# A change to a kernel

A Trainium2 kernel in Tile. Each change is traced through the code before it is run; then its result is given, and at the end why.

## The inputs

From the reference program:

~~~python
kernel_name = 'mk_seq_postln_d2_jaxref_r8_2a2c57'
~~~

The reference program's inputs, by name, type and shape:

~~~text
L0_attn_hidden_size: float32 [4, 256, 512]
L0_attn_Wq_c: float32 [192, 512]
L0_attn_bq_c: float32 [192]
L0_attn_Wq_up: float32 [6144, 192]
L0_attn_bq_up: float32 [6144]
L0_attn_Wkv_c: float32 [128, 512]
L0_attn_bkv_c: float32 [128]
L0_attn_Wkv_up: float32 [8192, 64]
L0_attn_bkv_up: float32 [8192]
L0_attn_Wo: float32 [512, 128]
L0_attn_bo: float32 [512]
L0_ffn_gate_wq: int32 [1376, 512]
L0_ffn_up_wq: int32 [1376, 512]
L0_ffn_down_wq: int32 [512, 1376]
L0_ffn_gate_scale: float32 [1376]
L0_ffn_up_scale: float32 [1376]
L0_ffn_down_scale: float32 [512]
L1_attn_wq: float32 [512, 6144]
L1_attn_wkv: float32 [512, 8256]
L1_attn_wo: float32 [4096, 512]
L1_ffn_W: float32 [512, 512]
L1_ffn_b: float32 [512]
L1_ffn_Wq: float32 [256, 512]
L1_ffn_Wk: float32 [256, 512]
L1_ffn_A: float32 [8, 16, 512]
L1_ffn_Bm: float32 [8, 512, 16]
~~~

## The kernel

This version passes the check below. Parts that the changes do not touch are left out, as marked.

~~~python
import math
from contextlib import ExitStack, contextmanager
import concourse.bass as bass
import concourse.tile as tile
from concourse import mybir
from concourse._compat import with_exitstack
from concourse.masks import make_identity
F32 = mybir.dt.float32
I32 = mybir.dt.int32
AF = mybir.ActivationFunctionType
ALU = mybir.AluOpType
AX = mybir.AxisListType
PSUM = bass.MemoryType.PSUM
P = 128
B, S, D = 4, 256, 512
N = B * S
NT = N // P
DC = D // P
NH = 32
GH = 4
NG = NH // GH
DN, DR, DV = 128, 64, 128
RQ, RKV = 192, 64
I = 1376
NI = -(-I // P)
NI2 = NI // 2
IL = I - 2 * NI2 * P
IW = [2 * P] * NI2 + [IL]
E, DK, R = 8, 32, 16
EPS = 1e-5
NEG = -1e30
QSCALE = 1.0 / math.sqrt(DN + DR)
@with_exitstack
def tile_decoder2(ctx: ExitStack, tc: tile.TileContext, a: dict, out: bass.AP):
    nc = tc.nc
    const = ctx.enter_context(tc.tile_pool(name="const", bufs=1))
    small = ctx.enter_context(tc.tile_pool(name="small", bufs=4))
    ps = {}
    @contextmanager
    def banks(name, **bufs):
        with tc.tile_pool(name=name, bufs=1, space=PSUM) as pool:
            ps["pool"], ps["bufs"] = pool, bufs
            yield
    def bank(tag, shape=(P, 512)):
        return ps["pool"].tile(list(shape), F32, tag=tag, name=f"ps_{tag}", bufs=ps["bufs"][tag])
    def wload(tag, shape, src):
        t = wts.tile(shape, F32, tag=tag, name=f"w_{tag}")
        nc.sync.dma_start(out=t, in_=src)
        return t
    def mm(o, pairs):
        for i, (l, r) in enumerate(pairs):
            nc.tensor.matmul(o, l, r, start=(i == 0), stop=(i == len(pairs) - 1))
    ident = const.tile([P, P], F32, name="ident")
    make_identity(nc, ident)
    mask = const.tile([P, 2, P], F32, name="mask")
# ... lines 56 to 60 left out
    dram = ctx.enter_context(tc.tile_pool(name="dram", bufs=1, space=bass.MemoryType.DRAM))
    xd = dram.tile([P, NT, D], F32, name="xd")
    attd = [dram.tile([P, GH, N], F32, name=f"attd{g}") for g in range(NG)]
    NV = NG // 2
    qd = [[dram.tile([P, 7, n, DN], F32, name=f"qd{n}_{g}") for n in (4, 3)] for g in range(NG)]
    vw = [[dram.tile([P, 7, 2, n, DV], F32, name=f"vw{n}_{g}") for n in (4, 3)] for g in range(NV)]
    vd = [dram.tile([P, NT, GH * DV], F32, name=f"vd{g}") for g in range(NG)]
    x = const.tile([P, NT, D], F32, name="x")
    xT = const.tile([P, DC, N], F32, name="xT")
    gsc = const.tile([P, NI], F32, name="gsc")
    usc = const.tile([P, NI], F32, name="usc")
    def layernorm(t, scalar=False):
        xt = x[:, t, :]
        if scalar:
            sq = small.tile([P, D], F32, name="sq", bufs=1)
            s1 = small.tile([P, 1], F32, name="s1")
            nc.scalar.activation(sq, xt, AF.Copy, accum_out=s1)
            nmean = small.tile([P, 1], F32, name="nmean")
            nc.vector.tensor_scalar(nmean, s1, -1.0 / D, None, ALU.mult)
            s2 = small.tile([P, 1], F32, name="s2")
            nc.scalar.activation(sq, xt, AF.Square, bias=nmean, accum_out=s2)
            ve = small.tile([P, 1], F32, name="ve")
            nc.vector.tensor_scalar(ve, s2, 1.0 / D, EPS, ALU.mult, ALU.add)
            sd = small.tile([P, 1], F32, name="sd")
            nc.scalar.activation(sd, ve, AF.Sqrt)
            rs = small.tile([P, 1], F32, name="rs")
            nc.vector.reciprocal(rs, sd)
            nmr = small.tile([P, 1], F32, name="nmr")
# ... lines 89 to 91 left out
        st = small.tile([P, 6], F32, name="st")
        nc.vector.bn_stats(st, xt)
        mv = small.tile([P, 2], F32, name="mv")
        nc.vector.bn_aggr(mv, st)
        ve = small.tile([P, 1], F32, name="ve")
        nc.vector.tensor_scalar(ve, mv[:, 1:2], EPS, None, ALU.add)
        sd = small.tile([P, 1], F32, name="sd")
        nc.scalar.activation(sd, ve, AF.Sqrt)
        rs = small.tile([P, 1], F32, name="rs")
        nc.vector.reciprocal(rs, sd)
        nc.vector.tensor_scalar(xt, xt, mv[:, 0:1], rs, ALU.subtract, ALU.mult)
    def turned(t, copy=nc.vector.tensor_copy):
        tp = bank("t", (P, DC, P))
        for d in range(DC):
            nc.tensor.transpose(tp[:, d, :], x[:, t, d * P:(d + 1) * P], ident)
        copy(xT[:, :, t * P:(t + 1) * P], tp)
    cmb = ctx.enter_context(tc.tile_pool(name="cmb", bufs=2))
    def combinations(eng, c, l11, l12, l21, l22):
        s2, s3, s4 = c
        eng.tensor_tensor(s3, l11, l21, ALU.subtract)
        eng.tensor_tensor(l21, l21, l22, ALU.add)
        eng.tensor_tensor(s2, l21, l11, ALU.subtract)
        eng.tensor_tensor(s4, l12, s2, ALU.subtract)
        return (l11, s2, l12, s3, l21, l22, s4)
    def thirds(c):
        return [c[:, i] for i in range(3)]
    def left(w, c):
        n = GH * DN // 2
        return combinations(nc.gpsimd, c, w[:, 0:2, :n], w[:, 2:4, :n], w[:, 0:2, n:], w[:, 2:4, n:])
    def inner_left(b, c):
        return combinations(nc.gpsimd, c, b[:, 0, :DN], b[:, 1, :DN], b[:, 0, DN:], b[:, 1, DN:])
    OUTER = ((2, 0), (1, 4), (3, 6), (5,))
    NP = NH // 2
    FP = 2
    ps0 = ExitStack()
    ps0.enter_context(banks("ps0", p=2, s=3, t=2, o=1))
    with tc.tile_pool(name="l0", bufs=1) as l0, tc.tile_pool(name="l0b", bufs=2) as l0b:
        wkn = l0.tile([P, NH, RKV + 1], F32, name="wkn")
        wma = l0.tile([P, P + 1, NH], F32, name="wma")
        wmb = l0.tile([P, P + 1, NP], F32, name="wmb")
        wmc = l0.tile([P, NP, 2], F32, name="wmc")
        qb = l0.tile([P, NH], F32, name="qb")
        bqn = l0.tile([P, NH], F32, name="bqn")
        wqc = l0.tile([P, DC, 2 * P], F32, name="wqc")
        wkvc = l0.tile([P, DC, DR + RKV], F32, name="wkvc")
        cb = l0.tile([P, 3], F32, name="cb")
        wvl = l0.tile([P, NP, DV], F32, name="wvl")
        bv = l0.tile([P, NH], F32, name="bv")
        wo0 = l0.tile([P, D], F32, name="wo0")
        bo = l0.tile([P, D], F32, name="bo")
        qcT = l0.tile([P, 2, N], F32, name="qcT")
        kT = l0.tile([P, N], F32, name="kT")
        cN = l0.tile([P, NT, RKV], F32, name="cN")
        def load_qn(g):
            t = l0b.tile([P, GH, RQ], F32, tag="wqn", name="wqn", bufs=NG)
            nc.sync.dma_start(out=t, in_=a["wqn"][:, g * GH:(g + 1) * GH, :])
            return t
        for c in range(DC):
            nc.scalar.dma_start(out=wqc[:, c, :], in_=a["wqc"][:, c, :])
            nc.scalar.dma_start(out=wkvc[:, c, :], in_=a["wkvc"][:, c, :])
# ... lines 152 to 171 left out
        same = l0b.tile([P, P], F32, tag="pT0", name="same")
        nc.gpsimd.memset(same, QSCALE)
        outs = [(bank("pst"[m]), hf, m) for hf in range(2) for m in range(3)]
        for c in range(DC):
            for pj, hf, m in outs:
                lhs = wkvc[:, c, :] if m == 2 else wqc[:, c, m * P:(m + 1) * P]
                nc.tensor.matmul(pj, lhs, xT[:, c, bass.ts(hf, 512)], start=(c == 0), stop=(c == DC - 1))
        for pj, hf, m in outs:
            cols = bass.ts(hf, 512)
# ... lines 181 to 198 left out
        bc = l0.tile([P, NH], F32, name="bc")
        def bias(h0, h1):
            n = h1 - h0
            wb = l0b.tile([P, n, RKV + 1], F32, tag="pT1", name="wb")
# ... lines 203 to 207 left out
            own = l0b.tile([P, n, RKV], F32, tag="pr", name="own", bufs=3)
# ... lines 209 to 223 left out
        def q_units(j):
# ... lines 225 to 228 left out
            def upper(hf):
                for n, h in enumerate(heads):
                    if hf == 0:
                        qh[h] = l0b.tile([P, N], F32, tag=f"qh{n}", name=f"qh{h}")
                    acc[n] = bank("p")
                    nc.tensor.matmul(
                        acc[n], wma[:, 1:, h], qcT[:, 0, bass.ts(hf, 512)], start=True, stop=False,
                    )
            def lower(hf):
                cols = bass.ts(hf, 512)
                for n, h in enumerate(heads):
                    half = slice(n * RKV, (n + 1) * RKV)
                    nc.tensor.matmul(
                        acc[n], wmb[half, 1:, j], qcT[half, 1, cols], start=False, stop=True,
                    )
                for n, h in enumerate(heads):
                    nc.scalar.activation(
                        qh[h][:, cols], acc[n], AF.Identity, bias=qb[:, h:h + 1], scale=QSCALE
                    )
# ... lines 248 to 250 left out
        beta = l0.tile([P, NT, NH], F32, name="beta")
        bT = l0b.tile([P, N], F32, tag="pc", name="bT", bufs=2 * FP)
# ... lines 253 to 266 left out
        oacc = l0.tile([P, N], F32, name="oacc")
        def scores0(j, b):
# ... lines 269 to 275 left out
            nmx = small.tile([P, 2, 2], F32, name="nmx")
# ... lines 277 to 279 left out
            nmb = small.tile([P, 2, 2], F32, name="nmb")
            nc.vector.tensor_tensor(nmb, nmx, be, ALU.subtract)
            bias = small.tile([P, 2, 2], F32, name="ebias")
            nc.vector.tensor_tensor(bias, nmb, be, ALU.add)
            pr = l0b.tile([P, 2, 2, S], F32, tag="pr", name="pr", bufs=3)
            sm = small.tile([P, 2, 2], F32, name="sm")
# ... lines 286 to 292 left out
        def softmax0(pr, sm):
            rc = small.tile([P, 2, 2], F32, name="rc")
            for i in range(2):
                nc.vector.reciprocal(rc[:, i, :], sm[:, i, :])
                for qt in range(2):
                    prs = pr[:, i, qt, :]
                    if i and qt:
                        nc.scalar.activation(prs, prs, AF.Copy, scale=rc[:, i, qt:qt + 1])
                    else:
                        nc.vector.tensor_scalar(prs, prs, rc[:, i, qt:qt + 1], None, ALU.mult)
            return pr
        def transposes0(pr):
            pTs = []
            for i in range(2):
# ... lines 307 to 312 left out
                pT = l0b.tile([P, 2, S], F32, tag=f"pT{i}", name=f"pT{i}")
# ... lines 314 to 317 left out
        def output0(j, b, pTs):
            if j not in pc:
                pc[j] = l0b.tile([P, N], F32, tag="pc", name=f"pc{j}", bufs=2 * FP)
            po = bank("o", (P, S))
            for kt in range(2):
                for i in range(2):
                    nc.tensor.matmul(
                        po[i * RKV:(i + 1) * RKV, :], cN[:, 2 * b + kt, :], pTs[i][:, kt, :],
                        start=(kt == 0), stop=(kt == 1),
                    )
            nc.scalar.copy(pc[j][:, bass.ts(b, S)], po)
        def value_unit(j0, hf):
            cols = bass.ts(hf, 512)
            pj = bank("s")
            mm(pj, [(wvl[:, j, :], pc[j][:, cols]) for j in range(j0, j0 + FP)])
            if j0 == 0:
                nc.vector.tensor_scalar(oacc[:, cols], pj, bvs, None, ALU.add)
            else:
                nc.vector.tensor_tensor(oacc[:, cols], pj, oacc[:, cols], ALU.add)
        def first_weights(name):
            t = cmb.tile([P, DC, IL + 2 * P], F32, tag="c", name=f"f0{name}")
            for c, out in ((NI2, t[:, :, :IL]), (0, t[:, :, IL:])):
                w, c0 = IW[c], c * DC * 2 * P
                for d in range(0, DC, 2):
                    wi = l0b.tile([P, 2, w], I32, tag="wqn", name="wi0", bufs=NG)
# ... lines 343 to 346 left out
            cf = cmb.tile([P, 3, 2, P], F32, tag="cc", name=f"c0{name}")
# ... lines 348 to 350 left out
        def prepare(src, db, dc):
            w = l0b.tile([P, DC, GH * DN], F32, tag="ws", name="ws")
            nc.sync.dma_start(out=w, in_=src)
            outer = left(w, [
                l0b.tile([P, 2, 2 * DN], F32, tag="wqn", name="ws1", bufs=NG) for _ in range(3)
            ])
            for p, pair in enumerate(OUTER):
                c = l0b.tile([P, 2, 3, DN], F32, tag="wqn", name="ws2", bufs=NG)
                for e, i in enumerate(pair):
# ... lines 360 to 362 left out
                    )
                nc.sync.dma_start(out=dc[:, 2 * p:2 * p + len(pair)], in_=c[:, :len(pair)])
        jobs = [(a["wv1"][2 * g + s], *(t[:, :, s] for t in vw[g])) for g in (3, 2, 1, 0) for s in range(2)]
        jobs += [(a["wq1"][g], *qd[g]) for g in range(NG)]
        pending, flush = [], []
        for j in range(NP):
# ... lines 369 to 375 left out
            for b in range(B):
                pr, sm = scores0(j, b)
                now = pending.pop(0) if len(pending) == 2 else None
                if now:
                    pTs = transposes0(now[2])
# ... lines 381 to 404 left out
    wts = ctx.enter_context(tc.tile_pool(name="wts", bufs=2))
    class Stored:
        def __init__(self, tiles, paired):
            self.tiles, self.paired, self.inner = tiles, paired, {}
        def get(self, p):
            pair = OUTER[p] if self.paired else OUTER[p // 2][p % 2:p % 2 + 1]
            bc = []
            for tag, n, src in (("qb", 4, self.tiles[0]), ("qc", 3, self.tiles[1])):
                t = wts.tile([P, 2, n, DN], F32, tag=tag, name=tag, bufs=3)
                if self.paired:
                    nc.sync.dma_start(out=t[:, :len(pair)], in_=src[:, 2 * p:2 * p + len(pair)])
                else:
                    nc.sync.dma_start(out=t, in_=src[:, p])
                bc.append(t)
            for e, i in enumerate(pair):
                b, c = ([t[:, e, k] if self.paired else t[:, :, k] for k in range(n)] for t, n in zip(bc, (4, 3)))
                self.inner[i] = (b[0], c[0], b[2], c[1], b[1], b[3], c[2])
    Q = 2 * P
    HN = N // 2
    x2 = {i: wts.tile([P, 4, Q], F32, tag=f"x2{i}", name=f"x2{i}", bufs=1) for i in (2, 0)}
    right, inner = {}, {}
    def xblock(k, m):
        return xT[:, 2 * k:2 * k + 2, m * HN:(m + 1) * HN]
    right[0], right[2], right[4], right[6] = xblock(0, 0), xblock(1, 0), xblock(0, 1), xblock(1, 1)
    def blocks2(i, eng=nc.vector):
        def xb(k, m):
            return right[i][:, k, m * Q:(m + 1) * Q]
        t1, t2, t3, t4 = (x2[i][:, n] for n in range(4))
        eng.tensor_tensor(t1, xb(0, 1), xb(0, 0), ALU.subtract)
        eng.tensor_tensor(t2, xb(1, 1), t1, ALU.subtract)
        eng.tensor_tensor(t3, xb(1, 1), xb(0, 1), ALU.subtract)
        eng.tensor_tensor(t4, xb(1, 0), t2, ALU.subtract)
        inner[i] = (xb(0, 0), t2, xb(1, 0), t3, t1, t4, xb(1, 1))
    with tc.tile_pool(name="f0", bufs=1) as f0:
        dsc = f0.tile([P, D], F32, name="dsc")
        nc.sync.dma_start(out=dsc, in_=a["rows"][:, 1, :])
        hT = f0.tile([P, NI, N], F32, name="hT")
        wd = f0.tile([P, NI, D], F32, name="wd")
        t2d = f0.tile([P, NI2, Q], F32, name="t2d")
        t3d = f0.tile([P, NI2, Q], F32, name="t3d")
        t4d = f0.tile([P, NI2, Q], F32, name="t4d")
        hd = f0.tile([P, 4, P], F32, name="hd")
        def load_wd(c):
            w = min(P, I - c * P)
            wi = wts.tile([P, D], I32, tag="qb", name="wid", bufs=3)
            nc.sync.dma_start(out=wi[:w], in_=a["wd"][c * P:c * P + w, :])
            nc.gpsimd.tensor_copy(wd[:w, c, :], wi[:w])
            nc.gpsimd.tensor_tensor(wd[:w, c, :], wd[:w, c, :], dsc[:w], ALU.mult)
        def minus(eng, out, l, r):
            eng.tensor_tensor(out, l, r, ALU.subtract)
        with tc.tile_pool(name="f0w", bufs=3) as f0w:
            def load_gu(name, c):
                w, c0 = IW[c], c * DC * 2 * P
                wi = wts.tile([P, DC, w], I32, tag="qb", name=f"wi{name}", bufs=3)
                nc.sync.dma_start(
                    out=wi, in_=a[name][:, c0:c0 + DC * w].rearrange("p (d i) -> p d i", d=DC)
                )
                wf = f0w.tile([P, DC, w], F32, tag="w", name=f"f{name}")
                for d in range(0, DC, 2):
                    nc.gpsimd.tensor_copy(wf[:, d:d + 2], wi[:, d:d + 2])
                l11, l12 = wf[:, 0:2, 0:P], wf[:, 2:4, 0:P]
                l21, l22 = wf[:, 0:2, P:], wf[:, 2:4, P:]
                cf = f0w.tile([P, 4, 2, P], F32, tag="c", name=f"c{name}")
# ... lines 468 to 473 left out
            def last_chunk(hf):
                cols = bass.ts(hf, 512)
                pg = bank("p")
                mm(pg[:IL], [(wl[0][:, d, :], xT[:, d, cols]) for d in range(DC)])
                pu = bank("s")
                mm(pu[:IL], [(wl[1][:, d, :], xT[:, d, cols]) for d in range(DC)])
                h = hT[:IL, NI - 1, cols]
                nc.scalar.activation(h, pg[:IL], AF.Silu, scale=gsc[:IL, NI - 1:NI])
                nc.vector.scalar_tensor_tensor(h, pu[:IL], usc[:IL, NI - 1:NI], h, ALU.mult, ALU.mult)
            def input_blocks(hf):
                def xb(k, m):
                    c0 = (2 * hf + m) * Q
                    return xT[:, 2 * k:2 * k + 2, c0:c0 + Q]
                t = f0.tile([P, 3, 2, Q], F32, name=f"xc{hf}")
                t2, t3, t4 = (t[:, i] for i in range(3))
                t1 = xb(0, 1)
                minus(nc.vector, t3, xb(1, 1), t1)
                minus(nc.vector, t1, t1, xb(0, 0))
                minus(nc.vector, t2, xb(1, 1), t1)
                minus(nc.vector, t4, xb(1, 0), t2)
                return (xb(0, 0), t2, xb(1, 0), t3, t1, t4, xb(1, 1))
            def products(lhs, rhs, dst):
                banks_of = {}
                def product(i, tag, first):
                    if first:
                        banks_of[tag] = bank(tag, (P, Q))
                    for k in range(2):
                        nc.tensor.matmul(
                            banks_of[tag], lhs[i][:, k, :], rhs[i][:, k, :],
                            start=first and k == 0, stop=k == 1, skip_group_check=True,
                        )
                    return banks_of[tag]
                def plus(o, acc, other):
                    nc.vector.tensor_tensor(o, acc, other, ALU.add)
                p1 = f0w.tile([P, Q], F32, tag="p1", name="p1", bufs=2)
# ... lines 509 to 520 left out
            for c in range(NI2):
# ... lines 522 to 526 left out
                for hf in range(2):
                    quarters = [slice((2 * hf + m) * Q, (2 * hf + m + 1) * Q) for m in range(2)]
                    cols = bass.ts(hf, 512)
                    up = f0w.tile([P, 2, 512], F32, tag="up", name="up", bufs=1)
# ... lines 531 to 540 left out
            def wblock(k, n):
                return wd[:, k * NI2:(k + 1) * NI2, n * Q:(n + 1) * Q]
# ... lines 543 to 548 left out
        pv = [Stored(vw[g], False) for g in range(NV)]
        vorder = [(3, 0), (3, 1), (2, 0), (2, 1)]
        vorder += [(g, p) for g in (3, 2, 1, 0) for p in range(7) if (g, p) not in vorder]
        with tc.tile_pool(name="f0d", bufs=2) as f0d:
            def sums(tt):
                def hb(k, m):
                    return hT[:, k * NI2:(k + 1) * NI2, (2 * tt + m) * P:(2 * tt + m + 1) * P]
                c = f0d.tile([P, 4, NI2, P], F32, name="sh")
# ... lines 557 to 566 left out
            def down(tt, lhs, last):
                banks_of = {}
                def product(i, tag, first, extra=None):
                    if first:
                        banks_of[tag] = bank(tag, (P, Q))
                    acc = banks_of[tag]
                    for k in range(NI2):
                        nc.tensor.matmul(
                            acc, lhs[i][:, k, :], rightd[i][:, k, :],
                            start=first and k == 0, stop=extra is None and k == NI2 - 1,
                            skip_group_check=True,
                        )
# ... lines 579 to 587 left out
                p1 = f0d.tile([P, Q], F32, name="p1d")
                def plus(o, acc):
                    nc.vector.tensor_tensor(o, acc, o, ALU.add)
# ... lines 591 to 603 left out
            for tt in range(NT // 2):
# ... lines 605 to 608 left out
                if tt == NT // 2 - 2:
                    for g, p in vorder[:3]:
                        pv[g].get(p)
                for m in range(2):
# ... lines 613 to 618 left out
                    blocks2(2)
                    blocks2(0)
    ps0.close()
    NSLOT = 3 * GH
    with banks("ps1", b0=1, b1=1, b2=1, s=2, t=2, o=1), \
            tc.tile_pool(name="l1", bufs=2) as l1, tc.tile_pool(name="l1x", bufs=1) as l1x:
        qn, kn, v = {}, {}, {}
        x2o = l1x.tile([P, 5 * GH, Q], F32, tag="x2o", name="x2")
        x2.update({i: x2o[:, 4 * n:4 * n + 4] for n, i in enumerate((1, 4, 3, 6, 5))})
        def xcomb(i, l, r):
            if i not in right:
                right[i] = l1x.tile([P, 2, HN], F32, tag=f"t{i}", name=f"t{i}")
            nc.vector.tensor_tensor(right[i], l, r, ALU.subtract)
        def input_blocks2():
            for t in (NT - 2, NT - 1):
                turned(t, nc.scalar.copy)
            xcomb(3, xblock(1, 1), xblock(0, 1))
            xcomb(4, xblock(0, 1), xblock(0, 0))
            xcomb(1, xblock(1, 1), right[4])
            blocks2(1)
            blocks2(4)
            xcomb(5, xblock(1, 0), right[1])
            for i in (3, 6, 5):
                blocks2(i, nc.gpsimd)
        def seven(multiply, shape, dst, scale=1.0, tags=("b0", "b1", "b2"), hold="p1", bufs=2):
            st, o = {}, {}
            b0, b1, b2 = tags
            def product(i, tag, first):
                if first:
                    st[tag] = bank(tag, (P, *shape))
                multiply(i, st[tag], first)
                return st[tag]
            def copy(key, acc):
                nc.scalar.activation(o[key], acc, AF.Copy, scale=scale)
            def plus(key, acc, other):
                nc.vector.scalar_tensor_tensor(o[key], acc, scale, o[other], ALU.mult, ALU.add)
            def first():
                o[None] = l1.tile([P, *shape], F32, tag=hold, name="p1", bufs=bufs)
                o.update({(n, m): dst(n, m) for n in range(2) for m in range(2)})
                copy(None, product(0, b0, True))
            return [
                first,
                lambda: plus((0, 1), product(1, b1, True), None),
                lambda: plus((1, 1), product(4, b2, True), None),
                lambda: copy((0, 0), product(2, b0, False)),
                lambda: plus((1, 1), product(3, b1, False), (1, 1)),
                lambda: plus((0, 1), product(6, b2, False), (0, 1)),
                lambda: plus((1, 0), product(5, b1, False), None),
            ]
        free, where = list(range(NSLOT)), {}
        def slot(key, shape=(P, N)):
            where[key] = free.pop(0)
            return l1.tile(list(shape), F32, tag=f"s{where[key]}", name=f"slot_{key}", bufs=1)
        class Weights:
            def __init__(self, src):
                self.src, self.inner = src, {}
            def load(self, slots=False):
                if slots:
                    self.w = [l1.tile([P, 2, D], F32, tag=f"s{n}", name="ws", bufs=1) for n in slots]
                    for k in range(2):
                        nc.sync.dma_start(out=self.w[k], in_=self.src[:, 2 * k:2 * k + 2])
                else:
                    w = l1.tile([P, DC, GH * DN], F32, tag="w", name="w", bufs=1)
                    nc.sync.dma_start(out=w, in_=self.src)
                    self.w = [w[:, 2 * k:2 * k + 2] for k in range(2)]
                    self.whole = w
            def combine(self):
                self.left = left(self.whole, thirds(cmb.tile([P, 3, 2, 2 * DN], F32, tag="c", name="c")))
            def get(self, p):
                c = cmb.tile([P, 2, 3, DN], F32, tag="cc", name="cc")
                for e, i in enumerate(OUTER[p]):
                    self.inner[i] = inner_left(self.left[i], thirds(c[:, e]))
        turn = [0]
        def tags_next():
            turn[0] += 1
            return ("b0", "b1", "b2") if turn[0] % 2 else ("b0", "b2", "b1")
        def woven(units):
            flat = [u for us in units for u in us]
            for n in range(1, len(units)):
                k = sum(len(us) for us in units[:n])
                flat[k - 1], flat[k] = flat[k], flat[k - 1]
            return flat
        def stages_qk(pr, g, store, scale):
            parts = {}
            def units_of(p):
                pair = OUTER[p]
                def multiply(k, acc, first):
                    for e, i in enumerate(pair):
                        nc.tensor.matmul(
                            acc[:, e, :], pr.inner[i][k], inner[i][k],
                            start=first and e == 0, stop=True, skip_group_check=True,
                        )
                def dst(n, m):
                    if p == 0:
                        return store[GH * g + n].rearrange("p (t m c) -> p m t c", t=2, m=2)[:, m]
                    return parts[p][:, 2 * n + m].rearrange("p (e c) -> p e c", e=2)[:, :len(pair)]
                def add(out, l, r):
                    for n in range(2):
                        def c(row, col):
                            h = store[GH * g + 2 * row + n][:, col * HN:(col + 1) * HN]
                            return h.rearrange("p (m c) -> p m c", m=2)
                        rr = c(*r) if isinstance(r, tuple) else parts[p].rearrange(
                            "p s (e c) -> p s e c", e=2)[:, 2 * n:2 * n + 2, pair.index(r)]
                        eng = nc.vector if g == 0 and n == 0 else nc.gpsimd
                        eng.tensor_tensor(c(*out), c(*l), rr, ALU.add)
                def begin():
                    if p == 0:
                        for n in range(GH):
                            store[GH * g + n] = slot((store is qn, GH * g + n))
                    else:
                        parts[p] = x[:, 4 * (p % 2):4 * (p % 2) + 4, :]
                def end():
                    if p == 0:
                        add((0, 0), (0, 0), (0, 1))
                    elif p == 1:
                        add((0, 1), (0, 1), 1)
                        add((1, 1), (0, 1), 4)
                    elif p == 2:
                        add((1, 0), (0, 1), 3)
                        add((0, 1), (1, 1), 6)
                        add((1, 1), (1, 1), 3)
                    else:
                        add((1, 0), (1, 0), 5)
                us = seven(multiply, (len(pair), Q), dst, scale, tags_next())
                us[0] = lambda u=us[0]: (begin(), u())
                us[-1] = lambda u=us[-1]: (u(), end())
                return [(u, len(pair)) for u in us]
            return [dict(units=units_of(p), ahead=lambda p=p: pr.get(p)) for p in range(len(OUTER))]
        def stages_v(g):
            pr, heads, st = pv[g], (2 * g, 2 * g + 1), {}
            def block(i=None):
                if i is None:
                    i = turnx[0] = (turnx[0] + 1) % 4
                    if i < 2:
                        return [x[:, 4 * i + 2 * k:4 * i + 2 * k + 2, :] for k in range(2)]
                    i += 2
                return [
                    l1.tile([P, 2, GH * DV], F32, tag=f"s{2 * i + k}", name="vb", bufs=1) for k in range(2)
                ]
            def result(n, m):
                if (n, m) not in st:
                    if g % 2:
                        st[n, m] = block(2 * n + m)
                    else:
                        h = heads[n]
                        if h not in v:
                            v[h] = l1.tile([P, NT, GH * DV], F32, tag="v", name=f"v{h}")
                        for mm in range(2):
                            st[n, mm] = [v[h][:, 4 * mm + 2 * k:4 * mm + 2 * k + 2, :] for k in range(2)]
                return st[n, m]
            def add(out, l, r):
                for k in range(2):
                    for t in range(2):
                        eng = nc.vector if k and t else nc.gpsimd
                        eng.tensor_tensor(out[k][:, t], l[k][:, t], r[k][:, t], ALU.add)
            def store(n, m):
                if g:
                    for k in range(2):
                        t0 = 4 * m + 2 * k
                        nc.sync.dma_start(out=vd[heads[n]][:, t0:t0 + 2, :], in_=st[n, m][k])
            def stage(p, tags):
                i = OUTER[p // 2][p % 2]
                def multiply(k, acc, first):
                    for t in range(2):
                        nc.tensor.matmul(
                            acc[:, t, :].rearrange("p (h c) -> p h c", h=2),
                            inner[i][k][:, t * P:(t + 1) * P], pr.inner[i][k],
                            start=first and t == 0, stop=True, skip_group_check=True,
                        )
                def dst(n, m):
                    if n == m == 0:
                        st[i] = result(0, 0) if i == 2 else result(0, 1) if i == 0 else block()
                    return st[i][m][:, :, n * 2 * DV:(n + 1) * 2 * DV]
                def end():
                    u = st.get(0)
                    if i == 0:
                        add(st[2], st[2], u)
                        store(0, 0)
                    elif i == 1:
                        add(u, u, st[1])
                    elif i == 4:
                        add(result(1, 1), u, st[4])
                    elif i == 3:
                        add(result(1, 0), u, st[3])
                    elif i == 6:
                        add(u, st[1, 1], st[6])
                        store(0, 1)
                        add(st[1, 1], st[1, 1], st[3])
                        store(1, 1)
                    elif i == 5:
                        add(st[1, 0], st[1, 0], st[5])
                        store(1, 0)
                us = seven(multiply, (2, 2 * DV), dst, tags=tags)
                us[-1] = lambda u=us[-1]: (u(), end())
                return us
            return stage
        turnx = [1]
        ov, even = {}, []
        def o_load(r):
            if r == 0:
                ov[0] = l1.tile([P, GH, N], F32, tag="v", name="att0")
                xo = l1x.tile([P, 5 * GH, Q], F32, tag="x2o", name="xo")
                ov[1] = xo[:, :4 * GH].rearrange("p (h t) c -> p h (t c)", t=4)
                odd = [xo[:, 4 * GH:], *(wts.tile([P, 4, Q], F32, tag=f"x2{i}", name=f"xo{i}", bufs=1) for i in (2, 0))]
                ov["c"] = ([
                    l1x.tile([P, 2, HN], F32, tag=f"t{i}", name=f"to{i}") for i in (1, 3, 5)
                ], [t.rearrange("p (h t) c -> p h (t c)", t=2) for t in odd])
            nc.sync.dma_start(out=ov[r % 2], in_=attd[r])
        def stages_o(pr, r):
            n, box, stages = D // 2, {}, []
            def ahead():
                r11, r12, r21, r22 = (
                    pr.w[k][:, :, m * n:(m + 1) * n] for k in range(2) for m in range(2)
                )
                u = cmb.tile([P, 3, 2, n], F32, tag="c", name="cu")
                u2, u3, u4 = thirds(u)
                nc.gpsimd.tensor_tensor(u3, r22, r12, ALU.subtract)
                nc.gpsimd.tensor_tensor(r12, r12, r11, ALU.subtract)
                nc.gpsimd.tensor_tensor(u2, r22, r12, ALU.subtract)
                nc.gpsimd.tensor_tensor(u4, r21, u2, ALU.subtract)
                box["right"] = (r11, u2, r21, u3, r12, u4, r22)
                l11, l12, l21, l22 = (
                    ov[r % 2][:, 2 * k:2 * k + 2, m * HN:(m + 1) * HN] for m in range(2) for k in range(2)
                )
                s2, s3, s4 = ov["c"][r % 2]
                eng = nc.gpsimd if r else nc.vector
                eng.tensor_tensor(s3, l11, l21, ALU.subtract)
                eng.tensor_tensor(l21, l21, l22, ALU.add)
                eng.tensor_tensor(s2, l21, l11, ALU.subtract)
                eng.tensor_tensor(s4, l12, s2, ALU.subtract)
                box["left"] = (l11, s2, l12, s3, l21, l22, s4)
            for t0 in (0, 2):
                st = {}
                xb = [[x[:, 4 * m + t0:4 * m + t0 + 2, k * n:(k + 1) * n] for k in range(2)] for m in range(2)]
                def product(i, tag, first, t0=t0, st=st):
                    if first:
                        st[tag] = bank(tag, (P, 2, n))
                    for tt in range(2):
                        for k in range(2):
                            nc.tensor.matmul(
                                st[tag][:, tt, :], box["left"][i][:, k, (t0 + tt) * P:(t0 + tt + 1) * P],
                                box["right"][i][:, k, :], start=first and tt == 0 and k == 0,
                                stop=k == 1, skip_group_check=True,
                            )
                    return st[tag]
                def plus(m, k, *args, xb=xb, product=product):
                    acc = product(*args)
                    nc.vector.tensor_tensor(xb[m][k], acc, xb[m][k], ALU.add)
                def first(st=st, product=product):
                    st["p1"] = l1.tile([P, 2, n], F32, tag="p1", name="po1")
                    nc.scalar.copy(st["p1"], product(0, "b0", True))
                def last(st=st, xb=xb, plus=plus):
                    plus(1, 0, 5, "b1", False)
                    for m, k in ((1, 1), (0, 1), (1, 0)):
                        nc.gpsimd.tensor_tensor(xb[m][k], xb[m][k], st["p1"], ALU.add)
                stages.append(dict(units=[(u, 4) for u in (
                    first,
                    lambda plus=plus: plus(0, 1, 1, "b1", True),
                    lambda plus=plus: plus(1, 1, 4, "b2", True),
                    lambda plus=plus: plus(0, 0, 2, "b0", False),
                    lambda plus=plus: plus(1, 1, 3, "b1", False),
                    lambda plus=plus: plus(0, 1, 6, "b2", False),
                    last,
                )]))
            stages[0]["ahead"] = ahead
            stages[0]["w"] = lambda: pr.load(False if r % 2 else even)
            return stages
        def scores1(h, b):
            sc = bank("s", (P, 3, P))
            q0, q1 = bass.ts(2 * b, P), bass.ts(2 * b + 1, P)
            mm(sc[:, 0, :], [(qn[h][:, q0], kn[h][:, q0])])
            mm(sc[:, 1:3, :], [(qn[h][:, q1], kn[h][:, b * S:(b + 1) * S])])
            diag = sc[:, 0:3:2, :]
            nc.vector.tensor_tensor(diag, diag, mask, ALU.add)
            nmx = small.tile([P, 2], F32, name="nmx")
            parts = (slice(0, 1), slice(1, 3))
            for qt, pt in enumerate(parts):
                nc.vector.tensor_reduce(nmx[:, qt:qt + 1], sc[:, pt, :], AX.XY, ALU.max, negate=True)
            pr = l1.tile([P, 3, P], F32, tag="pr", name="pr", bufs=3)
            sm = small.tile([P, 2], F32, name="sm")
            for qt, pt in enumerate(parts):
                nc.scalar.activation(
                    pr[:, pt, :], sc[:, pt, :], AF.Exp, bias=nmx[:, qt:qt + 1],
                    accum_out=sm[:, qt:qt + 1],
                )
            if b == B - 1:
                free.extend((where[(True, h)], where[(False, h)]))
            return pr, sm
        def softmax1(pr, sm):
            rc = small.tile([P, 2], F32, name="rc")
            nc.vector.reciprocal(rc, sm)
            for qt, pt in enumerate((slice(0, 1), slice(1, 3))):
                nc.scalar.activation(pr[:, pt, :], pr[:, pt, :], AF.Copy, scale=rc[:, qt:qt + 1])
            return pr
        def transposes1(pr):
            tp = bank("t", (P, 3, P))
            for i in range(3):
                nc.tensor.transpose(tp[:, i, :], pr[:, i, :], ident)
            pT = l1.tile([P, 3, P], F32, tag="pT", name="pT")
            nc.vector.tensor_copy(pT, tp)
            return pT
        def output1(h, b, pT):
            g, hh = divmod(h, GH)
            hv = slice(hh * DV, (hh + 1) * DV)
            po = bank("o", (P, S))
            nc.tensor.matmul(po, v[g][:, 2 * b, hv], pT[:, 0:2, :], start=True, stop=False)
            nc.tensor.matmul(po[:, P:], v[g][:, 2 * b + 1, hv], pT[:, 2, :], start=False, stop=True)
            att = l1.tile([P, S], F32, tag="att", name="att", bufs=3)
            nc.scalar.copy(att, po)
            nc.sync.dma_start(out=attd[g][:, hh, b * S:(b + 1) * S], in_=att)
        values = {g: stages_v(g) for g in range(NV)}
        groups = []
        for g in range(NG):
            wq, wk = Stored(qd[g], True), Weights(a["wk1"][g])
            sq, sk = stages_qk(wq, g, qn, QSCALE), stages_qk(wk, g, kn, 1.0)
            if g == NG - 1:
                groups.append([*sq[:3], *sk[:3]])
                rest = [sq[3], sk[3]]
            else:
                groups.append([*sq, *sk])
            if g:
                sq[0]["load"], sq[2]["load"] = wk.load, wk.combine
            else:
                first = [wk.load, wk.combine, *(st["ahead"] for st in (sk[0], *sq[:3]))]
                for st in (sk[0], *sq[:3]):
                    del st["ahead"]
            if g > 1:
                def values_of(g=g):
                    v[g] = l1.tile([P, NT, GH * DV], F32, tag="v", name=f"v{g}")
                    nc.sync.dma_start(out=v[g], in_=vd[g])
                sk[0]["load"] = values_of
        so = [stages_o(Weights(a["wo1"][r]), r) for r in range(NG)]
        flat = [st for grp in groups + [rest] + so for st in grp]
        for st, nxt in zip(flat, flat[1:]):
            if "ahead" in nxt and nxt is not so[0][0]:
                st["next"] = nxt["ahead"]
        flat[0]["next"] = flat[3]["ahead"]
        del flat[2]["next"]
        for r in range(1, NG - 1):
            so[r][0]["att"] = lambda r=r: o_load(r + 1)
            so[r][0]["load"] = so[r + 1][0]["w"]
        def back(t0):
            for t in (t0, t0 + 2):
                nc.sync.dma_start(out=x[:, t:t + 2, :], in_=xd[:, t:t + 2, :])
        so[0][0]["load"] = lambda: back(4)
        vunits = [values[g](p, ("s", "t", "o") if n % 2 else ("b0", "b1", "b2")) for n, (g, p) in enumerate(vorder)]
        for n, us in enumerate(vunits):
            def begin(n=n, u=us[0]):
                if n + 3 < len(vorder):
                    later = vorder[n + 3]
                    pv[later[0]].get(later[1])
                else:
                    first[n + 6 - len(vorder)]()
                if len(vorder) - 7 <= n < len(vorder) - 4:
                    first[n + 7 - len(vorder)]()
                u()
                if n == 1:
                    input_blocks2()
            us[0] = begin
        for u in woven(vunits):
            u()
        def units_of(stages):
            units = []
            for st in stages:
                def begin(st=st):
                    for key in ("load", "att", "next"):
                        if key in st:
                            st[key]()
                (u, w), rest = st["units"][0], st["units"][1:]
                units += [((lambda begin=begin, u=u: (begin(), u())), w), *rest]
            return units
        for u, _ in units_of(groups[0]):
            u()
        pending = None
        for g in range(NG):
            last = g == NG - 1
            units = units_of(rest + so[0] + so[1]) if last else units_of(groups[g + 1])
            total, at, todo = sum(w for _, w in units), 0, {}
            for u, w in units:
                todo.setdefault((2 * at + w) * 4 * GH * B // (4 * total), []).append(u)
                at += w
            for i in range(GH * B):
                h, b = GH * g + i // B, i % B
                pr, sm = scores1(h, b)
                for u in todo.get(2 * i, ()):
                    u()
                if pending:
                    pT = transposes1(pending[2])
                for u in todo.get(2 * i + 1, ()):
                    u()
                if pending:
                    output1(pending[0], pending[1], pT)
                pending = (h, b, softmax1(pr, sm))
                if last and i == 0:
                    o_load(0)
                    even.extend((free.pop(0), free.pop(0)))
                    for r in range(2):
                        so[r][0]["w"]()
                    so[0][0]["ahead"]()
                    o_load(1)
                    back(0)
        output1(pending[0], pending[1], transposes1(pending[2]))
        iscale = 1.0 / math.sqrt(DK)
        free[:] = [n for n in range(NSLOT) if n not in (*even, 5, 6, 7, 8)]
        def wslot(shape, src):
            t = slot(len(free), shape)
            nc.sync.dma_start(out=t, in_=src)
            return t
        wqk = [wslot([P, 2, 2 * E * DK], a["wqk"][:, 2 * k:2 * k + 2, :]) for k in range(2)]
        wA, wB = wslot([P, DC, E * R], a["wA"]), wslot([P, D], a["wB"])
        fb = wslot([P, D], a["rows"][:, 2, :])
        wf = l1.tile([P, DC, D], F32, tag="v", name="wf")
        nc.sync.dma_start(out=wf, in_=a["wf"])
        def routing(t):
            xts = [xT[:, d, bass.ts(t, P)] for d in range(DC)]
            pqk = bank("b1", (P, 2, E * DK))
            mm(pqk, [(xts[d], wqk[d // 2][:, d % 2, :]) for d in range(DC)])
            qs = l1.tile([P, E * DK], F32, tag="s5", name="qs", bufs=1)
            nc.scalar.copy(qs, pqk[:, 0, :])
            qk = l1.tile([P, E, DK], F32, tag="s6", name="qk", bufs=1)
            nc.vector.tensor_tensor(qk.rearrange("p e d -> p (e d)"), pqk[:, 1, :], qs, ALU.mult)
            se = small.tile([P, E], F32, name="se")
            nc.vector.tensor_reduce(se, qk, AX.X, ALU.add)
            nmx = small.tile([P, 1], F32, name="nmx1")
            nc.vector.tensor_reduce(nmx, se, AX.X, ALU.max, negate=True)
            nms = small.tile([P, 1], F32, name="nms")
            nc.vector.tensor_scalar(nms, nmx, iscale, None, ALU.mult)
            we = small.tile([P, E], F32, name="we")
            sm = small.tile([P, 1], F32, name="sm1")
            nc.scalar.activation(we, se, AF.Exp, bias=nms, scale=iscale, accum_out=sm)
            rc = small.tile([P, 1], F32, name="rc1")
            nc.vector.reciprocal(rc, sm)
            wn = small.tile([P, E], F32, name="wn")
            nc.vector.tensor_scalar(wn, we, rc, None, ALU.mult)
            return wn
        def expert_linear(t, wn):
            xts = [xT[:, d, bass.ts(t, P)] for d in range(DC)]
            ph = bank("b2", (P, E, R))
            mm(ph, [(xts[d], wA[:, d, :]) for d in range(DC)])
            hw = l1.tile([P, E, R], F32, tag="s7", name="hw", bufs=1)
            nc.vector.tensor_tensor(hw, ph, wn.unsqueeze(2).to_broadcast([P, E, R]), ALU.mult)
            tp = bank("t", (P, P))
            nc.tensor.transpose(tp, hw.rearrange("p e r -> p (e r)"), ident)
            hwT = l1.tile([P, P], F32, tag="s8", name="hwT", bufs=1)
            nc.scalar.copy(hwT, tp)
            po = bank("o")
            mm(po, [(xts[d], wf[:, d, :]) for d in range(DC)] + [(hwT, wB)])
            nc.gpsimd.tensor_tensor(x[:, t, :], x[:, t, :], fb, ALU.add)
            nc.vector.tensor_tensor(x[:, t, :], po, x[:, t, :], ALU.add)
            layernorm(t)
            nc.sync.dma_start(out=out[t * P:(t + 1) * P, :], in_=x[:, t, :])
        halves = ((0, 1, 4, 5), (2, 3, 6, 7))
        for r in range(2, NG):
            for n, st in enumerate(so[r]):
                for u, _ in units_of([st]):
                    u()
                if r == NG - 1:
                    for t in halves[n]:
                        layernorm(t)
        for t in halves[0]:
            turned(t, nc.scalar.copy)
        order = (*halves[0], *halves[1])
        wn = routing(order[0])
        for n, t in enumerate(order):
            now = wn
            if n in (1, 2):
                for t1 in halves[1][2 * n - 2:2 * n]:
                    turned(t1, nc.scalar.copy)
            if n + 1 < NT:
                wn = routing(order[n + 1])
            expert_linear(t, now)
def _layouts(i):
    import numpy as np
    def chunks(w):
        return w.reshape(-1, P, w.shape[1]).transpose(1, 0, 2)
    def groups(w):
        return w.reshape(DC, P, NG, GH * DN).transpose(2, 1, 0, 3)
    def int_chunks(w):
        wt = chunks(w.T)
        return np.concatenate([wt[:, :, 2 * c * P:2 * c * P + n].reshape(P, -1) for c, n in enumerate(IW)], axis=1)
    def columns(s):
        full = np.zeros((NI * P,), s.dtype)
        full[:I] = s
        return full.reshape(NI, P).T
    i = {k: np.asarray(v) for k, v in i.items()}
    x = i["L0_attn_hidden_size"].reshape(N, D)
    wqc = i["L0_attn_Wq_c"]
    bqc = i["L0_attn_bq_c"]
    q = np.concatenate([i["L0_attn_Wq_up"], i["L0_attn_bq_up"][:, None]], axis=1)
    q = q.reshape(NH, DN + DR, RQ + 1)
    qr = q[:, DN:].transpose(2, 1, 0)
    kv = np.concatenate([i["L0_attn_Wkv_up"], i["L0_attn_bkv_up"][:, None]], axis=1)
    kv = kv.reshape(NH, DN + DV, RKV + 1)
    wkv = i["L1_attn_wkv"]
    o = {
# ... lines 1114 to 1124 left out
        "wkn": np.concatenate([kv[:, :DN, RKV:], kv[:, :DN, :RKV]], axis=2).transpose(1, 0, 2),
        "wvl": kv[:, DN:, :RKV].reshape(NH // 2, 2, DV, RKV).transpose(1, 3, 0, 2).reshape(P, NH // 2, DV),
        "bv": kv[:, DN:, RKV].T,
        "wo0": i["L0_attn_Wo"].T,
# ... lines 1129 to 1138 left out
        "wv1": groups(
            wkv[:, NH * DN:NH * (DN + DV)].reshape(D, NG // 2, GH, 2, DV).transpose(0, 1, 3, 2, 4).reshape(D, NH * DV)
        ),
        "wo1": i["L1_attn_wo"].reshape(NG, GH, DV, D).transpose(0, 2, 1, 3),
        "wf": chunks(i["L1_ffn_W"].T),
        "wqk": chunks(np.concatenate([i["L1_ffn_Wq"], i["L1_ffn_Wk"]], axis=0).T),
# ... lines 1145 to 1148 left out
def kernel(**inputs):
# ... lines 1150 to 1153 left out
    for name, v in _layouts(inputs).items():
        arrays[f"in_{name}"] = v
        args[name] = nc.dram_tensor(
            f"in_{name}", v.shape, mybir.dt.from_np(v.dtype), kind="ExternalInput"
        ).ap()
    out = nc.dram_tensor("out_0", (N, D), F32, kind="ExternalOutput").ap()
# ... lines 1160 to 1164 left out
~~~

## The check

Each version is built for the chip and then run in the instruction-level simulator with its race detector on. The run must end, and the outputs must be finite and agree with the reference within bounds. A version can fail by a data race, a semaphore race, a deadlock, NaN or inf, wrong values, a read of memory that it has not written, or a refusal by the build. The simulator fills memory that was never written with NaN and refuses most reads of bytes that still belong to an earlier tile. Tile gives a tile its slot at its first write; tiles of one tag take their slots in the order in which the code first writes them, while other ready work may be reordered; a deadlock over slots is found when the kernel is built.

## Change 1, to the kernel above

~~~diff
--- before.py
+++ after.py
@@ -751,7 +751,10 @@
                     i = turnx[0] = (turnx[0] + 1) % 4
                     if i < 2:
                         return [x[:, 4 * i + 2 * k:4 * i + 2 * k + 2, :] for k in range(2)]
-                    i += 2
+                    if i == 2:
+                        t = l1.tile([P, DC, GH * DV], F32, tag="w", name="vb", bufs=1)
+                        return [t[:, 2 * k:2 * k + 2] for k in range(2)]
+                    i += 1
                 return [
                     l1.tile([P, 2, GH * DV], F32, tag=f"s{2 * i + k}", name="vb", bufs=1) for k in range(2)
                 ]
@@ -969,8 +972,7 @@
                     pv[later[0]].get(later[1])
                 else:
                     first[n + 6 - len(vorder)]()
-                if len(vorder) - 7 <= n < len(vorder) - 4:
-                    first[n + 7 - len(vorder)]()
+                    first[n + 3 - len(vorder)]()
                 u()
                 if n == 1:
                     input_blocks2()
~~~

### Trace

1. Hunk 1: in `block()` of `stages_v`, turn 2 now returns two views of an `l1` tile, `[P, DC, GH * DV]`, tag `"w"`, bufs=1. Turn 3 uses `i += 1`, so i=4 and tags s8, s9 (before: turn 2 had s8, s9 and turn 3 had s10, s11). Hunk 2: in `begin` of the value units, the window `len(vorder) - 7 <= n < len(vorder) - 4` goes; `first[n + 3 - len(vorder)]()` joins the else branch. This moves `wk.load`, `wk.combine` and the first `ahead` of `sk[0]`.

2. Shape and space. P × 4 × 512 F32 is 8 KiB per partition, the shape `Weights.load` already gives tag `"w"` (GH·DN = GH·DV = 512). Each view `t[:, 2 * k:2 * k + 2]` is [P, 2, 512], as before. `dst` indexes `st[i][m][:, :, n * 2 * DV:...]` and `add` indexes `[k][:, t]`, both fitting. Tags s10 and s11 remain for `slot`. No growth.

3. Turns by hand, `turnx = [1]`, stages ordered 2,0,1,4,3,6,5; the last five take `block()`. g=3: i=1 turn 2 (w), 4 turn 3 (s8, s9), 3 turn 0, 6 turn 1, 5 turn 2 (w). g=2: turns 3, 0, 1, 2 (w for i=6), 3. g=1: 0, 1, 2 (w for i=3), 3, 0. g=0: 1, 2 (w for i=4), 3, 0, 1. The rotation is still four buffers.

4. Does a new w tile meet a live one? `st[3]` lives longest: read at the end of stage 3 and again at `add(st[1, 1], st[1, 1], st[3])` after stage 6. For g=1 it then dies at the end of stage 6; the next w is g=0, i=4, several stages later. The others die at their own stage's end. s8/s9 have uses g3 i=4, g2 i=1, g2 i=5, g1 i=6, g0 i=3, each dead before the next, g0's `st[3]` ending at n=26. Explicit `block(2 * n + m)` returns s0..s7 only, so s8/s9 do not meet results. Closed.

5. Are the new tile's bytes written before reading? `first` and the six later units write all four `(n, m)` quarters; `(1, 0)` comes in the last unit, before `end()` reads. The vector instructions take at most one PSUM tensor input, and the gpsimd adds are SBUF only, as the Trainium skill's PSUM page requires.

6. Indices of `first`: len(vorder)=28, list of six: load, combine, sk[0] ahead, sq[0..2] ahead. n=25: 3 then 0; n=26: 4 then 1; n=27: 5 then 2. Each runs once. `combine` needs `self.whole`, set at n=25; `sk[0]` ahead needs `self.left`, set at n=26. Its `inner` is consumed in groups[0] after all of `sq`, later than n=27. The sq aheads are `Stored.get` and do not touch wk. Closed.

7. Suspicion: `woven` swaps the last unit of n=24 with the first of n=25, so `begin` of n=25 traces the `wk.load` DMA into w before n=24's last unit. g=0 i=4 is p=3, n=24, and holds w; its last unit still writes quarter (1, 0), and `end()` runs `add(result(1, 1), u, st[4])`. Can this cycle? The DMA waits for the release of the old w.

8. The release needs: matmuls into b1, held since n=24 began (n=25 uses s, t, o); n=24's own p1; `u`; and v[1] at tag v. v's previous holders are v[4], v[5], already stored through `vd`, and v[0]. With bufs=2, v[1] takes v[5]'s place. None depends on wk data, or on a later w tile. Nor does n=25's first unit need wk: it needs bank s, the p1 freed by n=23 and s8/s9. Only `combine` at n=26 reads wk. The load waits while other ready work proceeds: no cycle.

9. Would the load overwrite live bytes? The release depends on every accessor, including those traced after the load, so the DMA follows the gpsimd and vector adds. The same holds from w to g=1's `wk.load`, after combine and the inner reads. The cut-down lead costs time only.

10. `first` rotations in cmb: combine takes one c, and `sk[0]` ahead one cc, bufs 2, with no new order conflict against `sk[1]` ahead.

11. Weighing: no fault was found. The riskiest access is the `wk.load` DMA into w, traced ahead of n=24's final reads; the release after all accessors closes it, and step 8 shows no cycle. Should that fail, a slot deadlock at build is the likeliest form. The forecast is a pass.

Verdict before the run: it passes the check (chance of passing: 85 in 100).

### Result

The version passed the check. It also gave the right result on a Trainium2 chip.

## Why change 1 passed

A near version deadlocked:

~~~text
DeadlockException: Deadlock detected!
Tile cc_7119 (needed by I-7120, InstTensorTensor from kernel.py::111) is waiting for a slot of tag 'cc' (without tag= or offset=, a tile's tag is its name) of pool 'cmb' (bufs=2); all of that tag's slots are held by cc_6779, cc_7079.
Tile vb_6822 (needed by I-6837, InstTensorScalarPtr from kernel.py::654) is waiting for a slot of tag 'w' of pool 'l1' (bufs=1); all of that tag's slots are held by w_6707.
Tile ps_b0_6892 (needed by I-6893, InstMatmult from kernel.py::786) is waiting for a slot of tag 'b0' of pool 'ps1' (bufs=1); all of that tag's slots are held by ps_b0_6823.
[cut]
~~~

From that version to this one:

~~~diff
--- before.py
+++ after.py
@@ -973,6 +973,5 @@
                 else:
                     first[n + 6 - len(vorder)]()
-                if len(vorder) - 7 <= n < len(vorder) - 4:
-                    first[n + 7 - len(vorder)]()
+                    first[n + 3 - len(vorder)]()
                 u()
                 if n == 1:
~~~

The riskiest place is tag `"w"` of `l1`, bufs=1, now shared by the value blocks and layer 1's `wk`. A `wk` tile lives long: `left` returns views of it (`l11`, `l12`, `l21`, `l22`), and `get` reads `self.left[i]` up to `sk[3]`, whose `OUTER` entry `(5,)` is `l22`.

The last value block on tag w is g=0, i=4, at n=24. `first[n + 3 - len(vorder)]()` puts `wk.load` at n=25, so tile w is first written after that block's first write and simply waits for its release. That release needs only the scalar, vector and gpsimd work of n=24, none of which needs `wk`.

The near version kept `len(vorder) - 7 <= n < len(vorder) - 4`, which loads at n=21. Its message shows `vb_6822` waiting for tag w, held by `w_6707`. That w could go only after the `get` of `sk[3]`, which stands behind `cc_7119`; that tile waits for `cc_6779` or `cc_7079`, likely held by `sk[0]` and `sk[1]`, whose matmuls are written after the value stages and need bank b0, where `ps_b0_6892` waits for `ps_b0_6823`, the bank of the stage that fills `vb_6822`. That closes the cycle. That a tile is released after all its accessors is Tile's rule, and the message agrees.

The simulator passed, and the chip run gave the right result.

The trace in hindsight. The forecast was right. Steps 6 to 8 decided it: `wk.load` at n=25, the block's last use at n=24, and no dependence of that block on `wk`.

Step 8 is false in "Only `combine` at n=26 reads wk": `get` also reads w through `self.left`, first at n=27 for `OUTER[0]`, and later for `sk[1]` and `sk[3]`. Step 8 is also false that n=25's first unit needs "s8/s9": in SBUF `first` writes only p1, and the s8 and s9 tiles get their slots at later writes.

The pass settles the doubt over a cycle in step 7. No step rested on a left-out line.

To carry over. When a bufs=1 tag is given a second user, find the last reader of each tile, views included, and check that the release of an earlier tile needs no work that itself waits for a later tile of that tag.
